# A change to a kernel

A Trainium2 kernel in Tile. Each change is traced through the code before it is run; then its result is given, and at the end why.

## The inputs

From the reference program:

~~~python
kernel_name = 'mk_adj_resnorm_d4_adj_256_cd95d4'
~~~

The reference program's inputs, by name, type and shape:

~~~text
x: float32 [128, 64, 256]
adj: float32 [64, 64]
L0_gnn_W: float32 [256, 256]
L0_gnn_a: float32 [512, 1]
L1_gnn_W_lin: float32 [256, 256]
L1_gnn_W_val: float32 [256, 256]
L1_gnn_a: float32 [4, 64]
L1_gnn_W_out: float32 [256, 256]
L1_gnn_src: int32 [512]
L1_gnn_dst: int32 [512]
L2_gnn_W1: float32 [512, 256]
L2_gnn_b1: float32 [512]
L2_gnn_g1: float32 [512]
L2_gnn_be1: float32 [512]
L2_gnn_W2: float32 [256, 512]
L2_gnn_b2: float32 [256]
L2_gnn_g2: float32 [256]
L2_gnn_be2: float32 [256]
L3_gnn_Wg0: float32 [256, 256]
L3_gnn_bg0: float32 [256]
L3_gnn_Wg1: float32 [256, 256]
L3_gnn_bg1: float32 [256]
L3_gnn_Wih: float32 [4, 1024, 256]
L3_gnn_Whh: float32 [4, 1024, 256]
L3_gnn_bih: float32 [4, 1024]
L3_gnn_bhh: float32 [4, 1024]
~~~

## The kernel

This version passes the check below. Parts that the changes do not touch are left out, as marked.

~~~python
from contextlib import ExitStack
import concourse.bass as bass
import concourse.tile as tile
from concourse import mybir
from concourse.masks import make_identity
from concourse._compat import with_exitstack
F32 = mybir.dt.float32
F32R = mybir.dt.float32r
I32 = mybir.dt.int32
AF = mybir.ActivationFunctionType
OP = mybir.AluOpType
AX = mybir.AxisListType
# ... lines 13 to 16 left out
N = 64
# ... lines 18 to 20 left out
E = 512
EC = E // P
DH = 512
NQ = 16
PQ = 4
QT = 512
GQ = 8
BPS = 2
SROWS = BPS * GQ * HEADS
# ... lines 30 to 36 left out
def kernel_body(ctx: ExitStack, tc: tile.TileContext, i, out):
    nc = tc.nc
    const = ctx.enter_context(tc.tile_pool(name="const", bufs=1))
    small = ctx.enter_context(tc.tile_pool(name="small", bufs=4))
# ... lines 41 to 44 left out
    z_dram = [dram.tile([P, 2 * QT], F32, name=f"z_dram{q}") for q in range(NQ)]
    x3_dram = dram.tile([NB, N, D], F32, name="x3_dram")
    x2_dram = [dram.tile([P, PQ * D], F32, name=f"x2_dram{q}") for q in range(NQ)]
# ... lines 48 to 64 left out
    def rsqrt(dst, var, n):
        nc.vector.tensor_scalar_add(dst, var, LN_EPS)
        nc.gpsimd.tensor_tensor(dst, dst, mhalf[:, :n], OP.pow)
    def layernorm(dst, src, n, engine):
        st = small.tile([P, n, 6], F32, name="ln_st", bufs=5)
        mv = small.tile([P, n, 2], F32, name="ln_mv", bufs=5)
        both = small.tile([P, 2, n], F32, name="ln_rs", bufs=5)
        rs, ng = both[:, 0, :], both[:, 1, :]
        for r in range(n):
            nc.vector.bn_stats(st[:, r, :], src[:, r, :])
            nc.vector.bn_aggr(mv[:, r, :], st[:, r, :])
        rsqrt(rs, mv[:, :, 1], n)
        nc.vector.tensor_scalar_mul(ng, mv[:, :, 0], -1.0)
# ... lines 78 to 84 left out
    def given(do, *args, **more):
        traced = nc.cur_bb.bb.instructions
        first = len(traced)
        with ExitStack() as order:
            for e in latest.values():
                order.enter_context(tc.issue_after(e))
            r = do(*args, **more)
        for t in traced[first:]:
            if t.engine in (mybir.EngineType.PE, mybir.EngineType.DVE, mybir.EngineType.Activation,
                            mybir.EngineType.Pool):
                latest[t.engine] = t
        return r
    x_view = i["x"].rearrange("(q c p) d -> q p c d", c=PQ, p=P)
    with ExitStack() as two:
        A1 = two.enter_context(tc.tile_pool(name="main1", bufs=1)).tile([P, NQ - NA, 2 * QT], F32, name="A1")
# ... lines 100 to 103 left out
        vp = values.enter_context(tc.tile_pool(name="vp", bufs=1, side="right"))
# ... lines 105 to 120 left out
        class su:
            free = (NQ - NA) * 2 * QT
            @classmethod
            def tile(cls, shape, dtype, name):
# ... lines 125 to 132 left out
                elif len(shape) == 4:
# ... lines 134 to 181 left out
        def l0_a(q):
            L0[q] = {"x": xin.pop(q)}
# ... lines 184 to 224 left out
        def l0_e(q):
# ... lines 226 to 236 left out
            L0.pop(q)
            if q + 2 < NQ:
# ... lines 239 to 243 left out
        def l1_qv(q, c2):
# ... lines 245 to 247 left out
            for c in (2 * c2, 2 * c2 + 1):
# ... lines 249 to 257 left out
                for s in range(2):
# ... lines 259 to 261 left out
                    nc.scalar.activation(sp[r, s, c % 2, 0, q % BPS, c // 2, :], pq[r, D:], AF.Copy, scale=SLOPE)
# ... lines 263 to 265 left out
        def reduce_heads(four):
            q, b, _ = four[0]
            S = q // BPS
            if q % BPS == 0 and b == 0:
                pes[S] = bank([E], name="e", bufs=1)
            for k in range(KD):
                for q, b, u in reversed(four):
                    n, r0 = b % 2 * 2 + b // 2 % 2, (q % BPS * 2 + b // 4) * HEADS
                    nc.tensor.matmul(pes[S][n * CG:(n + 1) * CG, :],
# ... lines 275 to 285 left out
        def l1_softmax(S):
            pe = pes.pop(S)
            nc.tensor.matmul(pe, spads[S % 2], gath, start=False, stop=True)
# ... lines 289 to 296 left out
            sm[S] = e, up, dn
        def l1_sums(S):
            e, up, dn = sm[S]
            nc.vector.tensor_tensor_scan(up, keep, e, 0.0, OP.mult, OP.add)
            nc.vector.tensor_tensor_scan(dn[:, ::-1], seg[:, 1:][:, ::-1], up[:, ::-1], NEG, OP.add, OP.max)
        def l1_weights(S):
            e, up, dn = sm.pop(S)
            rows = []
            for row in (e, dn):
                p_ = bank([EC, P])
                for c in range(EC):
                    nc.tensor.transpose(p_[:, c, :], row[:, c * P:(c + 1) * P], ident)
                rows.append(p_)
            at = vp.tile([P, EC, SROWS], F32, name="at")
            rd = vp.tile([P, EC, SROWS], F32, name="rd")
            rd = rd.rearrange("p c (g r) -> p c g r", g=4)
            used = [t.rearrange("p c (g x r) -> p c x g r", g=4, x=2)[:, :, 0] for t in rows]
            nc.vector.reciprocal(rd, used[1])
            for c in range(EC):
                nc.vector.scalar_tensor_tensor(at[:, c, :].rearrange("p (g r) -> p g r", g=4), used[0][:, c],
                                               count[:, c:c + 1], rd[:, c], op0=OP.mult, op1=OP.mult)
            for c in range(EC):
                nc.gpsimd.indirect_dma_start(
                    out=table[S % 2][:, :], out_offset=bass.IndirectOffsetOnAxis(ap=place[:, c:c + 1], axis=0),
                    in_=at[:, c, :], in_offset=None)
            ld[S] = vp.tile([P, N, SROWS // 2], F32, name="ld")
            for s in range(2):
                half = table[S % 2][:PAIRS, :].rearrange("(d n) (s r) -> s d n r", n=N, s=2)[s]
                nc.sync.dma_start(ld[S][s * N:(s + 1) * N], half)
        def v_a(q):
            S, b = divmod(q, BPS)
            v = L1[q]["v"]
            am = vp.tile([P, PQ * HEADS, N], F32, name="am")
            nc.gpsimd.tensor_copy(am.rearrange("p (e r) n -> p e r n", e=2),
                                  ld[S].rearrange("p n (e b r) -> p b e r n", e=2, b=BPS)[:, b])
# ... lines 332 to 356 left out
        def v_c(q, one=True):
            x2 = L1.pop(q)["x2"]
            if one:
                both = bank([2, E], name="z", bufs=2)
                p_ = [both[:, s, :].rearrange("p (k c n) -> p k c n", k=KD, c=PQ) for s in range(2)]
# ... lines 362 to 371 left out
            if one:
                nc.scalar.activation(dst, both.rearrange("p s (b n) -> p s b n", n=N), AF.Copy)
# ... lines 374 to 393 left out
        ends = su.tile([P, 2, E], F32, name="ends")
# ... lines 395 to 421 left out
        def setup_ends():
            for n in range(2):
# ... lines 424 to 426 left out
                nc.vector.tensor_copy(ends[:, n, :], pe_)
# ... lines 428 to 433 left out
        def setup_gather():
            nc.vector.tensor_scalar(ohT, ends, node, None, op0=OP.is_equal)
# ... lines 436 to 444 left out
        def setup_signs():
            below = su.tile([P, KD], F32, name="below")
            nc.vector.tensor_scalar(below, acol, 0.0, None, op0=OP.is_lt)
            nc.vector.scalar_tensor_tensor(acol, acol, 0.0, below, op0=OP.is_gt, op1=OP.subtract)
# ... lines 449 to 485 left out
        def setup_segments():
            nc.vector.memset(seg, 0.0)
            nc.vector.tensor_tensor(seg[:, 1:E], ends[:, 0, 1:], ends[:, 0, :E - 1], OP.not_equal)
            nc.vector.tensor_scalar(keep, seg[:, :E], -1.0, 1.0, op0=OP.mult, op1=OP.add)
            nc.vector.tensor_scalar_mul(seg[:, 1:E], seg[:, 1:E], NEG)
        def setup_pairs():
            nc.vector.scalar_tensor_tensor(pair_r, ends[:, 1, :], float(N), ends[:, 0, :], op0=OP.mult, op1=OP.add)
# ... lines 493 to 528 left out
            nc.tensor.matmul(pd[:, 0:1], an, ones[:, 0:1], start=True, stop=True)
            nc.vector.tensor_add(deg[:, 2:3], deg[:, 0:1], pd[:, 0:1])
            nc.vector.tensor_sub(deg[:, 2:3], deg[:, 2:3], deg[:, 1:2])
            nc.gpsimd.tensor_tensor(deg[:, 3:4], deg[:, 2:3], mhalf[:, 0:1], OP.pow)
            dd = su.tile([P, P], F32, name="dd")
            nc.vector.tensor_scalar_mul(dd, ident, deg[:, 3:4])
            ph_ = bank([P])
            nc.tensor.matmul(ph_, an, dd, start=True, stop=True)
            nc.vector.tensor_scalar_mul(aht, ph_, deg[:, 3:4])
            pt = bank([P])
            nc.tensor.transpose(pt, bd, ident)
            nc.vector.tensor_copy(bdT, pt)
        setup = [setup_zero, setup_segments, setup_bias, setup_pairs]
        setup += [lambda c=c: setup_count(c) for c in range(EC)]
        setup += [setup_place, setup_adjacency]
        LAG = BPS + 1
        queue = []
        def step(do, n, *more):
            if not 0 <= n < NQ:
                return
            traced = nc.cur_bb.bb.instructions
            first = len(traced)
            if queue:
                with tc.issue_after(queue[-1]):
                    do(n, *more)
            else:
                do(n, *more)
            mine = [t for t in traced[first:] if t.engine == mybir.EngineType.PE]
            queue.extend(mine[-1:])
        def sums(q):
            reduce_heads([pend.pop(0) for _ in range(min(4, len(pend)))])
        for q in range(NQ):
            S = q // BPS - 1 if q % BPS == 0 else -1
            between = [
                [(l0_e, q + 1), (l0_a, q + 2)],
                [(sums, q if q else -1), (l1_softmax, S)],
                [(l1_sums, S), (l0_b, q + 2)],
                [(v_b, q - LAG - 1)],
                [(l1_weights, S), (l1_t, q + 1), (l0_c, q + 2)],
                [(sums, q), (l1_qv, q + 1, 0)],
                [(v_c, q - LAG - 1), (v_a, q - LAG)],
                [(l0_d, q + 2), (l1_qv, q + 1, 1)],
            ]
            for b in range(GQ):
                step(l1_graph, q, b)
                for do, n, *more in between[b]:
                    step(do, n, *more)
                if setup:
# ... lines 577 to 584 stand in the diff
        b1, g1, be1 = (vec(n, i[f"L2_gnn_{n}"], M1) for n in ("b1", "g1", "be1"))
        b2, g2, be2 = (vec(n, i[f"L2_gnn_{n}"], M2) for n in ("b2", "g2", "be2"))
        LAST = 4
        Z = [wb.tile([P, 2, QT], F32, name=f"Z{q}") for q in range(NQ - LAST)]
        st1 = wb.tile([P, M1, NQ, 6], F32, name="st1")
# ... lines 590 to 600 stand in the diff
        def hidden(q, m):
            return Z[q][:, m, :] if m < 2 else Aq(q)[:, (m - 2) * QT:(m - 1) * QT]
        ps_a = two.enter_context(tc.tile_pool(name="ps_a", bufs=5, space=PSUM, reuse_waits="tile"))
        pools = [ps_a] * 5
        banks = iter(range(10 ** 6))
        def pbank():
            return pools[next(banks) % len(pools)].tile([P, QT], F32, name="pz")
        def up(q, m):
            p_ = pbank()
            for k in range(KD):
                nc.tensor.matmul(p_, w1[:, k, m * P:(m + 1) * P], Aq(q)[:, k * QT:(k + 1) * QT],
                                 start=k == 0, stop=k == KD - 1)
            return p_
        def put(q, m, p_):
            nc.scalar.activation(hidden(q, m), p_, AF.Identity, bias=b1[:, m:m + 1])
            nc.vector.bn_stats(st1[:, m, q, :], hidden(q, m))
        def up_block(q):
            for m in range(2):
                put(q, m, up(q, m))
                if m == 0:
                    last_tail()
            pz = [up(q, m) for m in (2, 3)]
            for m in (2, 3):
                put(q, m, pz[m - 2])
        SW = [wb.tile([P, 4, 2, P], F32, name="SW0")]
        def weight_sums(S, a11, a12, a21, a22):
            for dst, a, b, op in ((2, a11, a21, OP.subtract), (0, a21, a22, OP.add),
                                  (1, 0, a11, OP.subtract), (3, a12, 1, OP.subtract)):
                a, b = (S[:, x] if isinstance(x, int) else x for x in (a, b))
                nc.gpsimd.tensor_tensor(S[:, dst], a, b, op)
        w1v = w1.rearrange("p k (g m c) -> p k g m c", g=2, m=2)
        w2v = w2.rearrange("p (g k) (m c) -> p g k m c", g=2, m=2)
        weight_sums(SW[0], *(w1v[:, k, :, m, :] for m in range(2) for k in range(2)))
        flat = lambda t: t.rearrange("p k c -> p (k c)")[:, :QT]
        rooms = [[gath, lb, keep], [flat(wv), seg[:, :QT], flat(w0)]]
        rooms_at = iter(range(10 ** 6))
        kept = [wb.tile([P, QT], F32, name=f"kept{n}") for n in range(4)] + [flat(wq)]
        jobs = iter(range(10 ** 6))
        def factor(j, a, S, b, T):
            if j == 1:
                return a(0, 0), b(0, 0)
            if j == 2:
                return a(0, 1), b(1, 0)
            if j == 3:
                return S[3], b(1, 1)
            if j == 4:
                return a(1, 1), T[3]
            return S[j - 5], T[j - 5]
        class Seven:
            def __init__(self, terms, bias, dst, stats, done=None, shape=lambda t: t, order=lambda do, *args: do(*args)):
                self.terms, self.bias, self.dst, self.stats, self.done = terms, bias, dst, stats, done
                self.shape, self.order = shape, order
                self.bank, self.kept = {}, {}
                n = next(jobs) % 2
                self.place = {1: kept[n], 6: kept[2], 5: kept[3], 7: kept[4]}
            def product(self, j):
                self.order(self.multiply, j)
                self.order(self.use, j, self.bank[self.at(j)])
            @staticmethod
            def at(j):
                return {1: 0, 2: 0, 6: 1, 7: 1, 4: 1, 5: 2, 3: 2}[j]
            def multiply(self, j):
                at = self.at(j)
                first = at not in self.bank
                if first:
                    self.bank[at] = pbank()
                for n, term in enumerate(self.terms):
                    lhs, rhs = factor(j, *term)
                    nc.tensor.matmul(self.bank[at], lhs, rhs, start=first and n == 0, stop=n == len(self.terms) - 1,
                                     skip_group_check=True)
            def keep(self, j):
                self.kept[j] = self.place[j]
                return self.kept[j]
            def use(self, j, p_):
                k, dst, shape = self.kept, self.dst, self.shape
                if j == 1:
                    nc.scalar.activation(self.keep(1), p_, AF.Copy)
                elif j == 6:
                    nc.vector.tensor_add(self.keep(6), p_, k[1])
                elif j == 5:
                    nc.scalar.activation(self.keep(5), p_, AF.Identity, bias=self.bias(1))
                elif j == 2:
                    nc.scalar.activation(dst(0, 0), shape(p_), AF.Identity, bias=self.bias(0))
                elif j == 3:
                    if len(self.terms) == 1:
                        nc.scalar.activation(dst(0, 1), shape(p_), AF.Identity, bias=self.bias(0))
                        nc.gpsimd.tensor_tensor(dst(0, 1), dst(0, 1), shape(k[6]), OP.add)
                    else:
                        nc.vector.scalar_tensor_tensor(dst(0, 1), shape(p_), self.bias(0), shape(k[6]),
                                                       op0=OP.add, op1=OP.add)
                elif j == 7:
                    nc.vector.tensor_add(self.keep(7), p_, k[1])
                    nc.gpsimd.tensor_tensor(dst(1, 1), shape(k[7]), shape(k[5]), OP.add)
                else:
                    nc.vector.scalar_tensor_tensor(dst(1, 0), shape(p_), self.bias(1), shape(k[1]),
                                                   op0=OP.add, op1=OP.add)
            def counted(self, m, n):
                self.order(self.stats, m, n)
            def tail(self):
                self.product(4)
                yield self.counted(1, 1)
# ... lines 702 to 708 stand in the diff
            next(feed, None)
            job.product(6)
            if len(job.terms) > 1:
                next(rest, None)
            next(feed, None)
            job.product(5)
            next(rest, None)
            next(feed, None)
            job.product(2)
            for _ in rest:
                pass
# ... lines 720 to 728 stand in the diff
            for job in late:
                for _ in job.tail():
                    pass
            late.clear()
# ... lines 733 to 742 stand in the diff
            t1 = b(0, 1)
            given(nc.gpsimd.tensor_tensor, t3, b(1, 1), t1, OP.subtract)
            yield
            given(nc.vector.tensor_sub, t1, t1, b(0, 0))
            given(nc.gpsimd.tensor_tensor, t2, b(1, 1), t1, OP.subtract)
            given(nc.gpsimd.tensor_tensor, t4, b(1, 0), t2, OP.subtract)
# ... lines 749 to 760 stand in the diff
        def pair(q, g):
            return lambda: up_job(q, g, T[q])
        fill = [one(n) for n in range(7)] + [pair(n, g) for n in (7, 9) for g in range(2)]
        sums_at = {4: 7, 6: 9}
        for n, (do, q) in enumerate([(v_b, NQ - LAG - 1), (v_c, NQ - LAG - 1)] + [
                (do, q) for q in range(NQ - LAG, NQ) for do in (v_a, v_b, v_c)]):
            do(q, *[False] * (do == v_c))
            fill[n]()
            if n in sums_at:
                T[sums_at[n]] = tile_sums(inputs(sums_at[n]))
        q = NQ - LAST - 1
        values.close()
        ps_b = two.enter_context(tc.tile_pool(name="ps_b", bufs=3, space=PSUM, side="right", reuse_waits="tile"))
        pools += [ps_b] * 3
        wc = two.enter_context(tc.tile_pool(name="wc", bufs=1, reuse_waits="tile"))
        Z += [wc.tile([P, 2, QT], F32, name=f"Z{q}") for q in range(NQ - LAST, NQ)]
        SW.append(wc.tile([P, 4, 2, P], F32, name="SW1"))
        weight_sums(SW[1], *(w2v[:, :, k, m, :] for m in range(2) for k in range(2)))
        wd = ctx.enter_context(tc.tile_pool(name="wd", bufs=1, side="right", reuse_waits="tile"))
        wg = [weights(wd, f"wg{n}", i[f"L3_gnn_Wg{n}"]) for n in range(2)]
        bg0 = vec("bg0", i["L3_gnn_bg0"], KD)
        bg1 = bcast(wd, "bg1", i["L3_gnn_bg1"])
        wih1 = wd.tile([P, KD, 3 * D], F32, name="wih1")
        v1 = i["WihT"][0].rearrange("(k p) c -> p k c", p=P)
        nc.sync.dma_start(wih1[:, :, :D], v1[:, :, :D])
        nc.sync.dma_start(wih1[:, :, D:], v1[:, :, 2 * D:])
        bias = wd.tile([P, SKIP, 8], F32, name="bias")
        bias2 = wd.tile([P, SKIP, 8], F32, name="bias2")
        nc.sync.dma_start(bias, i["L3_gnn_bih"].rearrange("s (m p) -> p s m", p=P))
        nc.sync.dma_start(bias2, i["L3_gnn_bhh"].rearrange("s (m p) -> p s m", p=P))
        wx = ctx.enter_context(tc.tile_pool(name="wx", bufs=4, side="right", reuse_waits="tile"))
        def load_x2(q):
            tiles = []
            for a in range(2):
                tiles.append(wx.tile([P, 2, D], F32, name="x2r"))
                nc.sync.dma_start(tiles[a].rearrange("p c d -> p (c d)"), x2_dram[q][:, a * 2 * D:(a + 1) * 2 * D])
            return tiles
        early = {n: load_x2(n) for n in range(2)}
        assert q == NQ - LAST - 1
        ends = range(NQ - LAST, NQ, 2)
        T = {ends[0]: tile_sums(inputs(ends[0]))}
# ... lines 802 to 814 stand in the diff
        def result(q, m):
            return Aq(q).rearrange("p (n m t) -> p n m t", n=PQ, m=M2)[:, :, m, :]
        def parts(t):
            return t.rearrange("p (n t) -> p n t", n=PQ)
        def leave(q, m, p_):
            nc.vector.tensor_scalar_add(result(q, m), parts(p_), b2[:, m:m + 1])
            if q >= NA and m == M2 - 1:
                nc.sync.dma_start(z_dram[q], Aq(q))
        def with_bias(m, q0, q1):
            means = st2[:, m, q0:q1, :].rearrange("p q (h s) -> p (q h) s", h=2)[:, :, 1]
            nc.vector.tensor_scalar_add(means, means, b2[:, m:m + 1])
        pz = {}
        def first(k, feed):
            for q in range(LAST):
                for m in range(M2):
                    if k == 0:
                        pz[q, m] = pbank()
                    given(down, q, m, pz[q, m], [k])
                    if k == M1 - 1:
                        given(nc.vector.bn_stats, st2[:, m, q, :], pz[q, m])
                        if m:
                            for n in range(M2):
                                given(leave, q, n, pz[q, n])
                    elif k == 0 and m == 0 and q in (0, 1):
                        next(rest, None)
                next(feed, None)
# ... lines 841 to 864 stand in the diff
                for n in range(2):
                    nc.sync.dma_start(z_dram[q + n], Aq(q + n))
            seven(Seven(terms[q], lambda m: b2[:, m:m + 1], lambda m, n: result(q + n, m), stats, done, parts, given),
                  feed)
            for _ in feed:
# ... lines 870 to 877 stand in the diff
            for q in range(LAST):
                if k == 0:
                    given(relu, q, 1)
                if k == 1:
                    given(relu, q, 2)
                    given(relu, q, 3)
# ... lines 884 to 889 stand in the diff
                        a = lambda m, i, g=k // 2: w2[:, 2 * g + i, m * P:(m + 1) * P]
                        T = sums_in_order(b)
                        next(T)
                    else:
                        terms.setdefault(q0, []).append((a, [SW[1][:, n, k // 2] for n in range(4)], b, next(T)))
                yield
        for k in range(M1):
            if k == 1:
                for _ in rest:
                    pass
            feed = beside(k)
            first(k, feed)
# ... lines 902 to 908 stand in the diff
        for m in range(M2):
            for q in ends:
                pz[q, m] = pbank()
                for k in range(M1):
                    given(down, q, m, pz[q, m], [k])
                    if m == 0:
                        next(rest, None)
                given(nc.vector.bn_stats, st2[:, m, q, :], pz[q, m])
                if m and q == ends[0]:
                    for n in range(M2):
                        given(leave, q, n, pz[q, n])
            given(with_bias, m, NQ - 2, NQ)
            given(normalisation, sc2, sh2, st2, g2, be2, m)
        for m in range(M2):
            given(nc.scalar.activation, result(q, m), parts(pz[q, m]), AF.Identity, bias=b2[:, m:m + 1])
        nc.sync.dma_start(z_dram[q], Aq(q))
        nc.vector.tensor_add(bias, bias, bias2)
    we = ctx.enter_context(tc.tile_pool(name="we", bufs=1, reuse_waits="tile"))
    work = ctx.enter_context(tc.tile_pool(name="work3", bufs=2, reuse_waits="tile"))
    late = ctx.enter_context(tc.tile_pool(name="late", bufs=2, reuse_waits="tile"))
    ps = ctx.enter_context(tc.tile_pool(name="ps3", bufs=1, space=PSUM, reuse_waits="tile"))
    out_view = out.rearrange("(b t) d -> b t d", t=N)
    GB = 16
    ST = 5
    NG = NB // GB
    NP = NG // 2
    assert GB * N == 2 * QT
    def gbank(shape):
        return ps.tile([P] + shape, F32, name="g", bufs=2)
    def lbank(shape):
        return ps.tile([P] + shape, F32, name="l", bufs=6)
    class Weights:
        ready = {}
        def __init__(self, p):
            self.p = p
        def load(self):
            x = we.tile([P, 8, 2 * D], F32, name="wx", bufs=2)
            h = we.tile([P, 7, 2 * D], F32, name="wh", bufs=2)
            self.tiles = x, h
            raw = [t[:, :4].rearrange("p k c -> p (k c)").rearrange("p (k c) -> p k c", k=KD) for t in (x, h)]
            if self.p in self.ready:
                for t, d in zip(self.tiles, self.ready[self.p]):
                    nc.sync.dma_start(t, d)
            else:
                for t, w in zip(raw, (i["WihT"], i["WhhT"])):
                    nc.sync.dma_start(t, w[self.p - 1].rearrange("(k p) c -> p k c", p=P))
            self.raw = [t.rearrange("p k (g m c) -> p k g m c", g=4, m=2) for t in raw]
            sums = [[t[:, j].rearrange("p (g c) -> p g c", g=4) for j in range(4, t.shape[1])] for t in (x, h)]
            self.S = [sums[0], [self.raw[1][:, 0, :, 1]] + sums[1]]
        def sums(self, n):
            a11, a12, a21, a22 = (self.raw[n][:, k, :, m] for k, m in ((0, 0), (1, 0), (0, 1), (1, 1)))
            S1, S2, S3, S4 = self.S[n]
            add, sub = OP.add, OP.subtract
# ... lines 962 to 966 left out
            self.ready.setdefault(self.p, []).append(d)
    def prepare(w):
        first = w.p not in w.ready
        w.load()
        yield
        if first:
            for n in range(2):
                w.sums(n)
                yield
    rb = work.tile([P, KD, P], F32, name="rb", bufs=1)
    ones = work.tile([P, P], F32, name="st", bufs=ST)
# ... lines 978 to 985 left out
    def turned(src):
        t = work.tile([P, 4, 4, 32], F32, name="st", bufs=ST)
        nc.vector.transpose(t, src.rearrange("p n (j t) -> p j n t", t=32))
        o = work.tile([P, 4, 4, 32], F32, name="st", bufs=ST)
# ... lines 990 to 1005 left out
    def gcn(g, half, bank, name):
        q = g * 2 + half
        here = A0[:, q % NA, :]
        x2r = early.pop(q, None) or load_x2(q)
        zs = [here[:, a * QT:(a + 1) * QT].rearrange("p (c m t) -> p c m t", c=2, m=KD) for a in range(2)]
        def scale(a):
            z = zs[a]
            for m in range(KD):
                nc.scalar.activation(z[:, :, m, :], z[:, :, m, :], AF.Identity,
                                     bias=sh2[:, m:m + 1], scale=sc2[:, m:m + 1])
        if q >= NA:
            nc.sync.dma_start(here, z_dram[q])
        else:
            for a in range(2):
                scale(a)
        yield
        def fetch(a):
            z = zs[a]
            if q >= NA:
                scale(a)
# ... lines 1026 to 1040 left out
        if q >= NA:
            came = []
            for a in range(2):
                came.append(fetch(a))
                yield
            for a in range(2):
                norm(a, came[a])
                yield
        else:
            for a in range(2):
                norm(a, fetch(a))
                yield
        x3 = here.rearrange("p (c d) -> p c d", c=PQ)
        p_ = neighbours(bank, lambda c, f: x3[:, c, f:f + 64])
        own = work if name == "hT" else late
        hT = own.tile([P, KD, QT], F32, name=name, bufs=2)
        dst = hT.rearrange("p k (c s n) -> p s (k c) n", c=PQ, s=2)
        nc.vector.tensor_copy(dst[:, 0], p_[0].rearrange("p k c n -> p (k c) n"))
        nc.scalar.activation(dst[:, 1], p_[1].rearrange("p k c n -> p (k c) n"), AF.Copy)
        yield
        hN = own.tile([P, KD, QT], F32, name=name, bufs=2)
        for m in range(KD):
# ... lines 1063 to 1069 left out
            yield
        ys = []
        for a in range(2):
# ... lines 1073 to 1078 left out
            y = work.tile([P, 2, D], F32, name="st", bufs=ST)
            nc.vector.tensor_add(y, p_, bg1[:, None, :].to_broadcast([P, 2, D]))
            ys.append(y)
            yield
# ... lines 1083 to 1085 left out
        dst = Hs[g // 2][:, g % 2].rearrange("p k t (h c s) -> p h s k c t", h=2, s=2)[:, half]
        nc.vector.tensor_scalar_max(dst[:, 0], p_[0], 0.0)
        nc.scalar.activation(dst[:, 1], p_[1], AF.Relu)
        yield
    def gate_of(n):
        return "ifgo".index(n), AF.Tanh if n == "g" else AF.Sigmoid
    def lstm(pair):
        H = Hs[pair]
        unit = 0
        for n in range(2):
            for w0 in range(0, N, QT // GB):
                Hw = H[:, n, :, w0:w0 + QT // GB, :]
                ends = []
                def gates(j):
                    i_, g_ = (late.tile([P, QT // GB, GB], F32, name="gate", bufs=6) for _ in range(2))
                    o = late.tile([P, QT // GB, GB], F32, name=("hid", "hs")[j], bufs=1)
# ... lines 1102 to 1112 left out
                    ends.append((o, g_))
                    if j == KD - 1:
                        for jj, (o, t) in enumerate(ends):
                            nc.vector.tensor_mul(Hw[:, jj], o, t)
                for j in range(KD):
                    given(gates, j)
                    yield "at", unit
                    unit += 1
        for p in range(2, SKIP + 1):
# ... lines 1122 to 1124 left out
            cell = late.tile([P, 2, 2, nw, GB], F32, name="cell", bufs=1)
            hid = late.tile([P, 2, 2, nw, GB], F32, name="hid", bufs=1)
            hsums = late.tile([P, 4, nw, GB], F32, name="hs", bufs=1)
# ... lines 1128 to 1131 left out
            def rows():
                return [late.tile([P, 2, nw, GB], F32, name="gate", bufs=6) for m in range(2)]
            def sums_of(dst, b11, b12, b21, b22, fast, slow, between=None):
                fast.tensor_tensor(dst[:, 0], b12, b11, OP.subtract)
                fast.tensor_tensor(dst[:, 1], b22, dst[:, 0], OP.subtract)
                if between:
                    between()
                slow.tensor_tensor(dst[:, 2], b22, b12, OP.subtract)
                slow.tensor_tensor(dst[:, 3], b21, dst[:, 1], OP.subtract)
            def input_sums(r, s):
                if s < p:
                    t = xsums[r, s] = late.tile([P, 4, nw, GB], F32, name="xs", bufs=2)
# ... lines 1144 to 1150 left out
            def output(r, s, m, o, t, groups):
                last = s == p - 1
                if last and p == SKIP:
                    for n in groups:
                        if (pair * 2 + n) not in lasts:
                            lasts[pair * 2 + n] = late.tile([P, 2, KD, P], F32, name="hd", bufs=3)
# ... lines 1157 to 1159 left out
                dst = inp(r, s, m) if last else hid[:, m]
# ... lines 1161 to 1168 left out
            def finish(n, r, s, tiles, m):
                c, t = cell[:, m], tiles[n][m]
                if n == "f":
                    nc.gpsimd.tensor_tensor(c, t, c, OP.mult)
                elif n == "i":
                    if s:
                        nc.vector.tensor_mul(t, t, tiles["g"][m])
                        nc.vector.tensor_add(c, c, t)
                    else:
                        nc.vector.tensor_mul(c, t, tiles["g"][m])
                elif n == "o":
                    output(r, s, m, tiles["o"], tiles["g"], (0, 1))
# ... lines 1181 to 1183 left out
            def plain(n, r, tiles):
                t = tiles[n] = rows()
                at, _ = gate_of(n)
                for m in (1, 0):
# ... lines 1188 to 1190 left out
                    for g in range(2):
                        one = banks[:, g] if joint else lbank([nw, GB])
                        for k in range(KD):
                            nc.tensor.matmul(one, w.raw[0][:, k, at, m, :], inp(r, 0, k)[:, g],
                                             start=k == 0, stop=k == KD - 1)
                        if not joint:
                            nc.scalar.activation(t[m][:, g], one, f, bias=b)
                    if joint:
                        nc.scalar.activation(t[m], banks, f, bias=b)
                for m in (1, 0):
                    finish(n, r, 0, tiles, m)
                    tanh(n, tiles, m)
            class Gate:
# ... lines 1204 to 1208 left out
                def part(self, j, src):
                    if not src:
                        if j in self.banks:
                            return
                        self.banks[j] = lbank([nw, GB])
                    r, s = self.r, self.s
                    a, S = w.raw[src], w.S[src]
                    lhs = {1: a[:, 0, self.at, 0], 2: a[:, 1, self.at, 0], 4: a[:, 1, self.at, 1]}.get(j)
                    if lhs is None:
                        lhs = S[{3: 3, 5: 0, 6: 1, 7: 2}[j]][:, self.at]
                    if j <= 3:
                        m, n = ((0, 0), (1, 0), (1, 1))[j - 1]
                        rhs = hid[:, m, n] if src else inp(r, s, m)[:, n]
                    else:
                        rhs = (hsums if src else xsums[r, s])[:, (3, 0, 1, 2)[j - 4]]
                    nc.tensor.matmul(self.banks[j], lhs, rhs, start=src == 0, stop=src == 1)
                def keep(self, j):
                    self.kept[j] = late.tile([P, nw, GB], F32, name="kept", bufs=5)
                    return self.kept[j]
                def product(self, j):
                    for src in range(2):
                        given(self.part, j, src)
                    given(self.use, j)
                def use(self, j):
# ... lines 1233 to 1235 left out
                    elif j == 2:
                        nc.vector.tensor_add(t[0][:, 0], b, k[1])
                    elif j == 6:
                        nc.vector.tensor_add(t[0][:, 1], b, k[1])
                    elif j == 7:
# ... lines 1241 to 1244 left out
                    elif j == 4:
# ... lines 1246 to 1252 left out
                def after(self, m):
                    given(finish, self.n, self.r, self.s, self.tiles, m)
# ... lines 1255 to 1257 left out
            for r in range(len(runs)):
                if p > 2:
                    yield "gap", unit
                for s in range(p):
                    last = s == p - 1
                    if s == 0:
                        tiles = {}
                        for at, n in enumerate("gio"):
# ... lines 1266 to 1270 left out
                            if at < 2:
                                yield "at", unit
                                unit += 1
                    else:
                        names = "fgio"
                        for at, n in enumerate(names):
# ... lines 1277 to 1298 left out
                            elif at < 3:
                                G.product(4)
                                G.product(3)
                            if at < 3:
                                yield "at", unit
# ... lines 1304 to 1310 left out
                        if p == SKIP and last:
# ... lines 1312 to 1314 left out
                        if p < SKIP or not last:
                            given(output, r, s, 0, o.tiles["o"], o.tiles["g"], (0,))
                    if not last:
                        tiles = {}
                        nxt = Gate("f", r, s + 1, tiles)
                        for j in (1, 5, 6, 7, 3, 2):
                            given(nxt.part, j, 0)
                    elif p < SKIP:
                        yield "wait", unit + 1
                    if s:
                        if p < SKIP or not last:
                            given(output, r, s, 1, o.tiles["o"], o.tiles["g"], (1,))
                        given(output, r, s, 0, o.tiles["o"], o.tiles["g"], (1,))
                        if p == SKIP and last:
                            given(output, r, s, 0, o.tiles["o"], o.tiles["g"], (0,))
                        given(hidden_sums, s, lambda: output(r, s, 1, o.tiles["o"], o.tiles["g"], (0,)))
                    else:
                        given(hidden_sums, s, lambda: None)
                    yield "at", unit
                    unit += 1
                    if not last:
                        yield "gap", unit
    def final(g, s, pieces=1):
        if s == SKIP - 1:
            h = lasts.pop(g)
        else:
            h = late.tile([P, 2, KD, P], F32, name="hd", bufs=3)
            for c in range(2):
                nc.gpsimd.tensor_copy(h[:, c].rearrange("p k (w b) -> p k w b", b=GB),
                                      Hs[g // 2][:, g % 2].rearrange("p k (c w s) b -> p c k w s b",
                                                                     c=2, s=SKIP)[:, c, :, :, s, :])
        rows = [v[g * GB:(g + 1) * GB].rearrange("b (c w s) d -> s c w b d", c=2, s=SKIP)[s]
                for v in (x3_dram, out_view)]
        xr = work.tile([P, 2, D], F32, name="x3r")
        for c in range(2):
            nc.sync.dma_start(xr[:, c, :], rows[0][c])
        for cs in ([(0, 1)] if pieces == 1 else [(0,), (1,)]):
            r = slice(cs[0], cs[-1] + 1)
            if pieces == 1:
                ht = turned(h.rearrange("p c m t -> p (c m) t"))
                yield
                xv = xr.rearrange("p c (m i f) -> p c m i f", m=KD, f=32)
                nc.vector.tensor_add(xv, ht, xv)
            else:
                ht = gbank([2, D])
                for c in cs:
                    for k in range(KD):
                        nc.tensor.transpose(ht[:, c, k * P:(k + 1) * P], h[:, c, k], ident)
                nc.vector.tensor_add(xr[:, r], ht[:, r], xr[:, r])
            o = work.tile([P, 2, D], F32, name="st", bufs=ST)
            layernorm(o[:, r], xr[:, r], len(cs), nc.gpsimd)
            for c in cs:
                nc.sync.dma_start(rows[1][c], o[:, c, :])
        yield
# ... lines 1369 to 1375 stand in the diff
    side = {}
    def put(pair, part, *keys):
        for key in keys:
            kind, u = key if isinstance(key, tuple) else ("at", key)
            side.setdefault((pair, kind, u), []).append(part)
    for n, u in [(2, 0), (3, 0), (2, 1), (2, 1), (3, 1), (3, 1), (2, 2), (2, 2), (3, 2), (3, 2), (2, 2), (3, 2)]:
        put(0, parts[n], u)
    put(0, first[0], 3, 4)
    put(0, first[1], 9, 11)
    def gap(u):
        return "gap", u
    def wait(u):
        return "wait", u
    for k in range(NP):
        if k:
            put(k, prepare(weights_of[k, 3]), 0)
            put(k, prepare(weights_of[k, 4]), 23)
        else:
            put(k, prepare(weights_of[k, 4]), 23, 26, 30)
        for n in range(2):
            g = k * 2 + n
            for s in range(SKIP - 1):
                u = 34 + 4 * s + 2 * n
                put(k, final(g, s), u, u + 2)
            if k < NP - 1:
                put(k + 1, final(g, SKIP - 1), n, n + 2)
        if k < NP - 1:
            put(k, prepare(weights_of[k + 1, 2]), 34)
            for n, keys in enumerate([
                    [0, 2, 3, 5, 6, 9, gap(11), 12, wait(15), 16, gap(18)],
                    [2, 5, 6, 8, 9, 19, wait(22), gap(22), gap(25), 26, gap(29)],
                    [6, 8, 9, 12, 13, 27, wait(33), gap(33), gap(36), 37, 38],
                    [9, 11, 12, 15, 16, 34, gap(40), 41, gap(44), 45, 46]]):
                put(k, gcn((k + 1) * 2 + n // 2, n % 2, gbank, "hT"), *keys)
    for k in range(NP):
        for kind, u in lstm(k):
            for part in side.pop((k, kind, u), []):
                given(next, part)
    assert not side, side.keys()
    for n in (1, 0):
        for _ in final((NP - 1) * 2 + n, SKIP - 1, pieces=2):
            pass
_AS_IS = ["adj", "L0_gnn_W", "L1_gnn_a", "L1_gnn_src", "L1_gnn_dst", "L2_gnn_b1", "L2_gnn_g1", "L2_gnn_be1",
          "L2_gnn_b2", "L2_gnn_g2", "L2_gnn_be2", "L3_gnn_Wg0", "L3_gnn_bg0", "L3_gnn_Wg1", "L3_gnn_bg1",
          "L3_gnn_bih", "L3_gnn_bhh"]
def _laid_out(inputs):
    import numpy as np
    a = {n: np.asarray(inputs[n]) for n in inputs}
# ... lines 1424 to 1426 left out
    o["W_linT"] = a["L1_gnn_W_lin"].T
    o["W_valT"] = a["L1_gnn_W_val"].T
    o["W_outT"] = a["L1_gnn_W_out"].T
    o["W1T"] = a["L2_gnn_W1"].T
    o["W2T"] = a["L2_gnn_W2"].T
# ... lines 1432 to 1448 left out
~~~

## The check

Each version is built for the chip and then run in the instruction-level simulator with its race detector on. The run must end, and the outputs must be finite and agree with the reference within bounds. A version can fail by a data race, a semaphore race, a deadlock, NaN or inf, wrong values, a read of memory that it has not written, or a refusal by the build. The simulator fills memory that was never written with NaN and refuses most reads of bytes that still belong to an earlier tile. Tile gives a tile its slot at its first write; tiles of one tag take their slots in the order in which the code first writes them, while other ready work may be reordered; a deadlock over slots is found when the kernel is built.

## Change 1, to the kernel above

~~~diff
--- before.py
+++ after.py
@@ -577,8 +577,9 @@
                     setup.pop(0)()
         sums(q)
         S = NQ // BPS - 1
-        for do in (l1_softmax, l1_sums, l1_weights):
-            do(S)
+        given(l1_softmax, S)
+        given(l1_sums, S)
+        l1_weights(S)
         ph.close()
         wb = two.enter_context(tc.tile_pool(name="wb", bufs=1, reuse_waits="tile"))
         M1, M2 = DH // P, D // P
@@ -590,11 +591,17 @@
         st2 = wb.tile([P, M2, NQ, 6], F32, name="st2")
         sc1, sh1 = (wb.tile([P, M1], F32, name=n) for n in ("sc1", "sh1"))
         sc2, sh2 = (const.tile([P, M2], F32, name=n) for n in ("sc2", "sh2"))
-        def normalisation(scale, shift, st, gamma, beta, m):
+        def normalisation(*args):
+            for part in halves(*args):
+                part()
+        def halves(scale, shift, st, gamma, beta, m):
             mv = wb.tile([P, 2], F32, name="bn_mv", bufs=4)
             c = slice(m, m + 1)
+            return [lambda: variance(mv, scale[:, c], st, m), lambda: affine(mv, scale, shift, gamma, beta, c)]
+        def variance(mv, dst, st, m):
             nc.vector.bn_aggr(mv, st[:, m, :, :].rearrange("p q s -> p (q s)"))
-            rsqrt(scale[:, c], mv[:, 1:2], 1)
+            rsqrt(dst, mv[:, 1:2], 1)
+        def affine(mv, scale, shift, gamma, beta, c):
             nc.vector.tensor_mul(scale[:, c], scale[:, c], gamma[:, c])
             nc.vector.tensor_mul(shift[:, c], mv[:, 0:1], scale[:, c])
             nc.vector.tensor_sub(shift[:, c], beta[:, c], shift[:, c])
@@ -702,7 +709,10 @@
                 yield self.counted(1, 0)
                 if self.done:
                     self.order(self.done)
-        late = []
+        late, aside = [], []
+        def one_aside():
+            if aside:
+                given(aside.pop(0))
         def seven(job, feed=iter(())):
             rest = late.pop(0).tail() if late else iter(())
             job.product(1)
@@ -720,9 +730,11 @@
             next(feed, None)
             job.product(3)
             job.counted(0, 0)
+            one_aside()
             next(feed, None)
             job.product(7)
             job.counted(0, 1)
+            one_aside()
             next(feed, None)
             late.append(job)
         def last_tail():
@@ -733,10 +745,10 @@
         def tile_sums(b):
             t2, t3, t4 = rooms[next(rooms_at) % len(rooms)]
             t1 = b(0, 1)
-            nc.gpsimd.tensor_tensor(t3, b(1, 1), t1, OP.subtract)
-            nc.vector.tensor_sub(t1, t1, b(0, 0))
-            nc.gpsimd.tensor_tensor(t2, b(1, 1), t1, OP.subtract)
-            nc.gpsimd.tensor_tensor(t4, b(1, 0), t2, OP.subtract)
+            given(nc.gpsimd.tensor_tensor, t3, b(1, 1), t1, OP.subtract)
+            given(nc.vector.tensor_sub, t1, t1, b(0, 0))
+            given(nc.gpsimd.tensor_tensor, t2, b(1, 1), t1, OP.subtract)
+            given(nc.gpsimd.tensor_tensor, t4, b(1, 0), t2, OP.subtract)
             return [t1, t2, t3, t4]
         def sums_in_order(b):
             t2, t3, t4 = rooms[next(rooms_at) % len(rooms)]
@@ -749,12 +761,12 @@
             yield [t1, t2, t3, t4]
         def inputs(q):
             return lambda k, n: Aq(q + n)[:, k * QT:(k + 1) * QT]
-        def up_job(q, g, T, done=None, **more):
+        def up_job(q, g, T, done=None, feed=iter(()), **more):
             a = lambda m, k: w1[:, k, (2 * g + m) * P:(2 * g + m + 1) * P]
             dst = lambda m, n: hidden(q + n, 2 * g + m)
             stats = lambda m, n: nc.vector.bn_stats(st1[:, 2 * g + m, q + n, :], dst(m, n))
             seven(Seven([(a, [SW[0][:, n, g] for n in range(4)], inputs(q), T)],
-                        lambda m: b1[:, 2 * g + m:2 * g + m + 1], dst, stats, done, **more))
+                        lambda m: b1[:, 2 * g + m:2 * g + m + 1], dst, stats, done, **more), feed)
         T = {}
         def one(q):
             return lambda: up_block(q)
@@ -802,13 +814,23 @@
         given(up_block, q)
         T[ends[1]] = tile_sums(inputs(ends[1]))
         def finish(g):
-            return lambda: [normalisation(sc1, sh1, st1, g1, be1, 2 * g + m) for m in range(2)]
-        for g in range(2):
-            for q in ends:
-                up_job(q, g, T[q], finish(g) if q == ends[-1] else None, order=given)
+            def done():
+                for m in range(2):
+                    aside.extend(halves(sc1, sh1, st1, g1, be1, 2 * g + m))
+            return done
         def relu(q, m):
             h = hidden(q, m)
             nc.scalar.activation(h, h, AF.Relu, bias=sh1[:, m:m + 1], scale=sc1[:, m:m + 1])
+        def early_relus():
+            yield
+            for q in range(LAST):
+                yield
+                given(relu, q, 0)
+        for g in range(2):
+            for q in ends:
+                last = q == ends[-1]
+                up_job(q, g, T[q], finish(g) if last else None, feed=early_relus() if last and g else iter(()),
+                       order=given)
         def down(q, m, p_, ks):
             for k in ks:
                 nc.tensor.matmul(p_, w2[:, k, m * P:(m + 1) * P], hidden(q, k), start=k == 0, stop=k == M1 - 1)
@@ -841,24 +863,26 @@
         terms = {}
         def prepare(q):
             terms[q] = []
+            later = [(k, n) for k in range(M1) for n in range(2)]
+            def one():
+                k, n = later.pop(0)
+                given(relu, q + 2 + n, k)
             for g in range(2):
-                for k in range(2):
-                    for n in range(2):
-                        given(relu, q + n, 2 * g + k)
-                    if k == 0:
-                        yield
                 b = lambda k, n, g=g: hidden(q + n, 2 * g + k)
                 a = lambda m, k, g=g: w2[:, 2 * g + k, m * P:(m + 1) * P]
                 T = sums_in_order(b)
-                yield next(T)
+                next(T)
+                one()
+                yield
                 terms[q].append((a, [SW[1][:, n, g] for n in range(4)], b, next(T)))
+                one()
                 if g == 0:
-                    yield
-        def ready(q):
-            for k in range(M1):
-                for n in range(2):
-                    given(relu, q + n, k)
+                    one()
                 yield
+            one()
+            yield
+            one()
+            one()
         def down_job(q, feed):
             stats = lambda m, n: nc.vector.bn_stats(st2[:, m, q + n, :], result(q + n, m))
             def done():
@@ -870,8 +894,6 @@
                 pass
         rooms += [[Z[n // 2][:, n % 2] for n in range(3 * g, 3 * g + 3)] for g in range(2)]
         rest = late.pop(0).tail()
-        for q in range(LAST):
-            given(relu, q, 0)
         def beside(k):
             q0 = LAST
             early = [(q0 + n, j) for j in (2 * (k // 2), 2 * (k // 2) + 1) for n in range(2)]
@@ -884,6 +906,9 @@
                 else:
                     if k < 3:
                         given(relu, *early[q])
+                if k >= 2:
+                    given(relu, q0 + 2 + q % 2, 2 * (k - 2) + q // 2)
+                one_aside()
                 if k % 2 and q in (0, 1):
                     if q == 0:
                         b = lambda i, n, g=k // 2: hidden(q0 + n, 2 * g + i)
@@ -902,7 +927,7 @@
         for m in range(M2):
             given(with_bias, m, 0, LAST)
         for q in range(LAST, NQ - 2, 2):
-            down_job(q, prepare(q + 2) if q + 2 < NQ - 2 else ready(q + 2))
+            down_job(q, prepare(q + 2) if q + 2 < NQ - 2 else iter(()))
         ends = range(NQ - 2, NQ)
         rest = late.pop(0).tail()
         pz = {}
@@ -1369,7 +1394,7 @@
     weights_of = {(k, p): Weights(p) for k in range(NP) for p in range(2, SKIP + 1)}
     parts = [gcn(n // 2, n % 2, gbank if n % 2 == 0 else lbank, "hT" if n % 2 == 0 else "xs") for n in range(4)]
     first = [prepare(weights_of[0, p]) for p in (2, 3)]
-    for n in [0, 0, 0, 1, 0, 1, 0, 1, 0, 1, 0, 1, 2, 0, 1, 0, 1, 3, 1, 2, 2, 1, 3, 3]:
+    for n in [0, 0, 0, 1, 1, 0, 1, 0, 0, 1, 0, 0, 1, 1, 0, 2, 1, 3, 1, 1, 2, 2, 3, 3]:
         given(next, parts[n])
     for part in first:
         next(part)
~~~

### Trace

1. The diff, hunk by hunk.
 - `l1_softmax` and `l1_sums` for the last S go through `given`.
 - `normalisation` becomes `halves`, which returns two closures, `variance` and `affine`. They touch `bn_mv` (bufs=4), `sc1`, `sh1`.
 - `aside` and `one_aside` are new. `seven` pops one closure after `counted(0, 0)` and one after `counted(0, 1)`.
 - `tile_sums` goes through `given`, with the same operands.
 - `up_job` gains `feed`.
 - `finish(g)` now only extends `aside`. `early_relus` feeds the last up job.
 - `prepare(q)` applies relu to q+2, and `ready` goes.
 - The loop of `relu(q, 0)` for q in 0..3 before `beside` goes.
 - `beside` gains relus for k >= 2 and a `one_aside()`.
 - The last `down_job` gets an empty feed.
 - The order of the gcn parts changes.

2. `given` on the softmax, the sums and `tile_sums`. It enters `issue_after` for instructions already traced, so each new edge points backward in the trace. No operand changes. In `tile_sums` t3 still reads t1 before t1 is overwritten. Nothing fails here.

3. `halves` keeps the arithmetic. `variance` writes mv and sc1[:, c], and `affine` reads both. `mv` is created once per call and c is a per-call local, so the closures do not share a late-bound m. In `done`, m reaches `halves` as a value. Four `bn_mv` tiles are needed for g=0 and g=1 together, plus later ones, against bufs=4, and each is first written in list order.

4. Do columns 0 and 1 of sc1 exist before their relus? `ends` is 12, 14. The jobs run (g0,12), (g0,14), (g1,12), (g1,14). `done` of (g0,14) is the end of its tail, which (g1,12) drains with `for _ in rest` before `product(3)`. `aside` then holds var0, aff0, var1, aff1. Job (g1,12) pops var0 and aff0, and job (g1,14) pops var1 after product 3 and aff1 after product 7.

5. `early_relus` in job (g1,14). `seven` calls `next(feed, None)` before 6, 5, 2, 3 and 7 and once at the end: six calls. Call 1 stops at the first yield and call 2 at the yield for q=0. Calls 3, 4, 5 and 6 emit relu(0,0), relu(1,0), relu(2,0) and relu(3,0). Column 0 was completed in the previous job. The removed loop of four relus is replaced exactly.

6. `beside(0)`: relu(q, 1) for q 0..3 reads column 1, complete after aff1 in step 4. `early[q]` for k=0 gives (4,0), (5,0), (4,1), (5,1), again columns 0 and 1. The `one_aside()` in this pass finds an empty list, provided that `done` of (g1,14) has not yet run.

7. When does `done` of (g1,14) run? `rest = late.pop(0).tail()` is its tail: `self.product(4)`, `yield self.counted(1, 1)`, `yield self.counted(1, 0)`, then `self.order(self.done)`. In `first(0, feed)` the line `elif k == 0 and m == 0 and q in (0, 1): next(rest, None)` advances it twice: the first stops after counted(1,1), the second after counted(1,0). The third advance is `if k == 1: for _ in rest: pass`. So `done` runs just ahead of `beside(1)`.

8. Before the change, that `done` traced the normalisations for m = 2 and 3 on the spot, so both columns were written before any k=1 relu. After it, `done` only does `aside.extend(halves(sc1, sh1, st1, g1, be1, 2 * g + m))`, giving var2, aff2, var3, aff3, with no instruction traced.

9. Does anything drain `aside` before the k=1 relus? `first(1, feed)` traces `down` for q=0 with both m, then `next(feed, None)` enters `beside(1)` at q=0. Its body runs `if k == 1: given(relu, q, 2)` and `given(relu, q, 3)`, and only further down `one_aside()`. Neither `down` nor `first` pops `aside`, and `seven` is not called between. So relu(0,2) is traced with `bias=sh1[:, 2:3], scale=sc1[:, 2:3]` while var2 is still an unexecuted closure, and relu(0,3) reads column 3 in the same state.

10. By hand for k=1: q=0 reads columns 2 and 3, then pops var2. q=1 reads them, then pops aff2. q=2 reads a finished column 2 and an unwritten column 3, then pops var3. q=3 reads column 3 as the bare rsqrt, with sh1[:, 3] unwritten, then pops aff3. Only q=2 and q=3 for m=2 are right.

11. Could another line have written those columns? Both `sc1` and `sh1` come from `wb.tile([P, M1], F32, ...)`, and the printed writers are only `variance` and `affine`, each on `slice(m, m+1)`. Tile derives a dependency from traced order, so the later write waits for the read. It cannot supply the value. The tile has its slot through column 0, but the bytes of columns 2 and 3 are either never written or left by a tile of the closed pools.

12. The rest, briefly. `beside` for k=2,3 adds relu(6 + q%2, 2*(k-2)+q//2): (6,0), (7,0), (6,1), (7,1), then (6,2), (7,2), (6,3), (7,3), all eight. `prepare(q)` calls `one()` eight times: per g one after next(T) and one after the append, one extra for g=0, and three at the end (2+1+2+3 = 8). That covers q+2 and q+3 once each. For the last prepare, q+2 is NQ-2, which replaces `ready`. The gcn list has 24 entries before and after, eight of 0, nine of 1, three or four each of 2 and 3. A reordering of generators whose bodies are partly left out is not judged further.

13. Weighing. The relu coverage is complete, but the scale and shift for hidden columns 2 and 3 are read ahead of their first write, on every schedule, at the first `next(feed)` of k=1. The relu of Z[0]'s partner block is the first consumer. Whatever the old bytes are, the simulator refuses the read. The root event is a read of unwritten or stale bytes, which comes before any NaN in an output. The forecast is a failure by such a read.

Verdict before the run: it reads memory that it has not written, or goes out of bounds (chance of passing: 4 in 100).

### Result

The version read memory that it had not written, or went out of bounds.

~~~text
RuntimeError: Attempt to read data for sbuf tensor sh1_5312 (id: 592) accessed memory that's potentially conflicting with
  - u_5148 (line 282, id: 561)
~~~

## Trying a fix

Steps 7 to 10 found it: `sh1_5312` is the bias of `relu(0, 2)`, and the conflicting bytes are those of `u_5148`, likely an earlier tile of a closed pool. The repair has to empty `aside` after `rest` is drained and before `beside(1)` starts.

~~~diff
--- before.py
+++ after.py
@@ -923,4 +923,6 @@
                 for _ in rest:
                     pass
+            while aside:
+                one_aside()
             feed = beside(k)
             first(k, feed)
~~~

At k=1 the exhausted `rest` has put var2, aff2, var3 and aff3 in `aside`; the loop traces all four, in that order, before any relu of columns 2 and 3. At the other k the list is empty. No tile or byte is added, and `bn_mv` still has four slots. The remaining risk is a second fault hidden so far, in the moved relus or in the new gcn order with its shared `st` slots; the relu counts hold, so passing is likely. Chance of passing: 88 in 100.

The patched version passed the check.

The run confirms that emptying `aside` before `beside(1)` cures the fault; nothing ran on a chip. It gives up spreading the g=1 closures among the relus: `one_aside()` in `beside` now finds an empty list. By the trace order, calling `normalisation` at once in `done` for g=1 would serve too (not run). That `sh1` is "the bias of `relu(0, 2)`" is read from the trace order: the message names no reader. The moved relus and the gcn order were not tested alone.

## Why change 1 failed

Tile orders accesses as they are traced: a read traced ahead of a column's first write cannot be given that later value. That such a read happened here comes from the code's trace order and the message. Before the change, `done` traced the normalisations on the spot while `rest` was drained, ahead of `beside(1)`. A chip would be harmed too (not run): the code itself gives the activation unset scale and bias.

The trace in hindsight. The forecast was right; steps 7 to 10 decided it. A false step, harmless: step 12, "eight of 0, nine of 1, three or four each of 2 and 3"; both lists hold nine of 0, nine of 1, three of 2 and three of 3, 24 in all. The message settles the doubt of steps 11 and 13: the bytes were an earlier tile's, and the simulator refused the read. The order of the gcn parts rested on left-out lines; the patched version keeps the changed order and passed.

To carry over. When work traced on the spot becomes closures in a queue, count where each is put in and popped, and check that every closure is traced before the first instruction that needs a value it writes.
